# A change to a kernel

A Trainium2 kernel in raw Bass. Each change is traced through the code before it is run; then its result is given, and at the end why.

## The inputs

From the reference program:

~~~python
kernel_name = 'mk_seq_postln_d1_jaxref_r4_1cc643'
_drawn_inputs = setup_inputs
def setup_inputs(seed: int=0):
    np.random.seed(seed)
    _w = jnp.asarray
    def _L0_attn_setup():
        import jax, jax.numpy as jnp
        import numpy as np
        B, T, C = (4, 512, 256)
        H = 16
        D = C // H
        key = jax.random.key(seed)
        k1, k2, k3, k4, k5 = jax.random.split(key, 5)
        s = 0.02
        return {'x': jax.random.normal(k1, (B, T, C), dtype=jnp.float32), 'Wqkv': jax.random.normal(k2, (C, 3 * C), dtype=jnp.float32) * s, 'bqkv': jnp.zeros((3 * C,), dtype=jnp.float32), 'Wout': jax.random.normal(k3, (C, C), dtype=jnp.float32) * s, 'bout': jnp.zeros((C,), dtype=jnp.float32)}
    _L0_attn_in = _L0_attn_setup()
    def _L0_ffn_setup():
        import jax, jax.numpy as jnp
        import numpy as np
        D_IN, D_HID = (256, 1024)
        def _ternary(key, shape):
            return jax.random.randint(key, shape, -1, 2).astype(jnp.float32)
        def _tlin(x, w, s):
            return jnp.einsum('bsi,oi->bso', x, w) * s
        key = jax.random.key(seed)
        ks = jax.random.split(key, 12)
        inv = lambda fan: 1.0 / np.sqrt(fan).astype(np.float32)
        return {'x': jax.random.normal(ks[0], (4, 512, D_IN), dtype=jnp.float32), 'w1_w': _ternary(ks[1], (D_HID, D_IN)), 'w1_s': jax.random.uniform(ks[2], (D_HID,), dtype=jnp.float32) * inv(D_IN), 'w2_w': _ternary(ks[3], (D_HID, D_IN)), 'w2_s': jax.random.uniform(ks[4], (D_HID,), dtype=jnp.float32) * inv(D_IN), 'h1_w': _ternary(ks[5], (D_HID, D_HID)), 'h1_s': jax.random.uniform(ks[6], (D_HID,), dtype=jnp.float32) * inv(D_HID), 'h2_w': _ternary(ks[7], (D_HID, D_HID)), 'h2_s': jax.random.uniform(ks[8], (D_HID,), dtype=jnp.float32) * inv(D_HID), 'w3_w': _ternary(ks[9], (D_IN, D_HID)), 'w3_s': jax.random.uniform(ks[10], (D_IN,), dtype=jnp.float32) * inv(D_HID)}
    _L0_ffn_in = _L0_ffn_setup()
    _d = {'L0_attn_x': _L0_attn_in['x'], 'L0_attn_Wqkv': _L0_attn_in['Wqkv'], 'L0_attn_bqkv': _L0_attn_in['bqkv'], 'L0_attn_Wout': _L0_attn_in['Wout'], 'L0_attn_bout': _L0_attn_in['bout'], 'L0_ffn_w1_w': _L0_ffn_in['w1_w'], 'L0_ffn_w1_s': _L0_ffn_in['w1_s'], 'L0_ffn_w2_w': _L0_ffn_in['w2_w'], 'L0_ffn_w2_s': _L0_ffn_in['w2_s'], 'L0_ffn_h1_w': _L0_ffn_in['h1_w'], 'L0_ffn_h1_s': _L0_ffn_in['h1_s'], 'L0_ffn_h2_w': _L0_ffn_in['h2_w'], 'L0_ffn_h2_s': _L0_ffn_in['h2_s'], 'L0_ffn_w3_w': _L0_ffn_in['w3_w'], 'L0_ffn_w3_s': _L0_ffn_in['w3_s']}
    _x0 = _d['L0_attn_x']
    _d['L0_attn_x'] = jax.random.normal(jax.random.fold_in(jax.random.key(seed), 1), (16, 512, 256), dtype=_x0.dtype)
    del _x0
    return _d
def setup_inputs(seed=0):
    import zlib
    import numpy as np
    out = dict(_drawn_inputs(seed))
    spreads = {'L0_attn_bqkv': (0.0, 0.1), 'L0_attn_bout': (0.0, 0.1)}
    factors = {'L0_attn_Wqkv': 4.786,
     'L0_ffn_w1_w': 8.0,
     'L0_ffn_w1_s': 8.0,
     'L0_ffn_w2_w': 8.0,
     'L0_ffn_w2_s': 8.0,
     'L0_ffn_h1_w': 8.0,
     'L0_ffn_h1_s': 8.0,
     'L0_ffn_h2_w': 8.0,
     'L0_ffn_h2_s': 8.0,
     'L0_ffn_w3_w': 8.0,
     'L0_ffn_w3_s': 8.0}
    for name, (base, spread) in spreads.items():
        noise = np.random.default_rng([zlib.crc32(name.encode()), seed]).standard_normal(out[name].shape)
        drawn = base * np.exp(spread * noise) if base else spread * noise
        out[name] = jnp.asarray(drawn.astype(out[name].dtype))
    for name, factor in factors.items():
        out[name] = (out[name] * factor).astype(out[name].dtype)
    return out
~~~

## The kernel

This version passes the check below. Parts that the changes do not touch are left out, as marked.

~~~python
from contextlib import ExitStack
import numpy as np
import concourse.bass as bass
from concourse import mybir
F32 = mybir.dt.float32
F32R = mybir.dt.float32r
BF16 = mybir.dt.bfloat16
I32 = mybir.dt.int32
ACT = mybir.ActivationFunctionType
ALU = mybir.AluOpType
AX_X = mybir.AxisListType.X
P = 128
B, T, C = 16, 512, 256
H = 16
D = C // H
HID = 1024
SCALE = float(D) ** -0.5
# ... lines 18 to 20 left out
CB = C // P
KB = HID // P
TB = T // P
HALF = T // 2
# ... lines 25 to 32 stand in the diff
def plan_iteration():
# ... lines 34 to 96 stand in the diff
        n = 2 if kind == "den_turn" else 1 if (kind, off, args) in BANKED else 0
        for m in range(n):
            key = (kind, off, args + (m,)) if kind == "den_turn" else (kind, off, args)
# ... lines 100 to 102 left out
BANKS = ring_banks()
def steps_of(i):
    return [s for s in STEPS if i is None or 0 <= i + s[1] < B]
def over(nc, base, name, shape, dt):
    return nc.alloc_sbuf_tensor_at(name, shape, dt, offset=base)
def build(nc, x, xT, w_qk, w_v, w_out, w_ffn, cols_in, b_out, s3, out):
    with ExitStack() as ctx:
        def sb(name, shape, dt=F32):
            return ctx.enter_context(nc.sbuf_tensor(name, shape, dt))
        def psum(name, shape):
            return ctx.enter_context(nc.psum_tensor(name, shape, F32))
        def sem(name):
            return ctx.enter_context(nc.semaphore(name))
        def dram(name, shape):
            return nc.dram_tensor(name, shape, F32, kind="Internal").ap()
        W1 = sb("W1", [P, CB, HID], F32R)
        W2 = sb("W2", [P, CB, HID], F32R)
# ... lines 120 to 122 left out
        FFN = (W1, W2, H1, H2, W3)
        Wqk = sb("Wqk", [P, CB, NG, P])
        Wv = sb("Wv", [P, CB, C])
        Wout = sb("Wout", [P, CB, C])
        Qs = sb("Qs", [P, 2, PAIRS, T], F32R)
        Ks = sb("Ks", [P, 2, PAIRS, T], F32R)
        Vo = sb("Vo", [P, TB, H, VW])
# ... lines 130 to 156 stand in the diff
        b_tot = sb("b_tot", [P, C])
        s3b = sb("s3b", [P, C])
        cols = sb("cols", [P, 40])
        bqk_c, bv_c = cols[:, 0:NG], cols[:, 4:6]
# ... lines 161 to 167 stand in the diff
        lowmax = sb("lowmax", [P, 16])
        ones_c = sb("ones_c", [P, 1])
        flag = sb("flag", [1, 1], I32)
        pS = psum("pS", [P, 2, T])
        pM = psum("pM", [P, 2, T])
# ... lines 173 to 188 stand in the diff
        qk_lo, m_done, nm_lo_done, gated, ffn_full, h_lo = map(sem, ("qk_lo", "m_done", "nm_lo_done", "gated", "ffn_full", "h_lo"))
        x1_lo, rc_done, o_norm, ln1, ln2 = map(sem, ("x1_lo", "rc_done", "o_norm", "ln1", "ln2"))
        mask_done, x_lo, xr_ready, ln1_pow, ln2_pow = map(sem, ("mask_done", "x_lo", "xr_ready", "ln1_pow", "ln2_pow"))
# ... lines 192 to 198 stand in the diff
        def held(eng):
            eng.sem_inc(passed, 1)
        def pipeline(eng, body):
            for i in (-1, 0, 1, 2):
# ... lines 203 to 212 stand in the diff
            return T - kt * P
        def m_cols(t):
            return (t + 1) * P
        block = ctx.enter_context(nc.Block())
        @block.sync
        def _(sp):
# ... lines 219 to 224 stand in the diff
            sp.dma_start(s3b[:], s3.rearrange("(a n) -> a n", a=1).broadcast_to([P, C])).then_inc(params_in, 16)
            def move(i, steps):
# ... lines 227 to 235 stand in the diff
                        need(sp, ln1, b * LN1)
                        held(sp)
                        sp.dma_start(xr[:], x[bass.ds(b, 1)].rearrange("a (t p) c -> p (a t) c", p=P)).then_inc(x_in, 16)
# ... lines 239 to 273 stand in the diff
                        held(sp)
                        if g == 0:
                            need(sp, y_ready, b * 2)
                        held(sp)
                        for j in range(G):
                            at = 64 * (g % 2) + D * j
                            sp.dma_start(Oc[at:at + D, g // 2], Osb[32 * j:32 * j + D]).then_inc(o_moved, 16)
                        sp.dma_start(den_d[g * G:(g + 1) * G], Osb[D:P:32, :]).then_inc(o_moved, 16)
                    elif kind == "den":
# ... lines 283 to 289 stand in the diff
                        half, = a
                        sp.wait_ge(ln2, b * LN2 + 6 * half + 6)
# ... lines 292 to 294 left out
            for i in (-1, 0, 1, 2):
                move(i, steps_of(i))
                if i == -1:
                    sp.wait_ge(raw_in, 16 * len(FFN))
                    for w, r in zip(FFN, raw):
# ... lines 300 to 306 stand in the diff
        def _(pool):
            nc.gpsimd.memset(ident[:], 0.0).then_inc(consts, 1)
            nc.gpsimd.memset(mask[:], 0.0).then_inc(consts, 1)
            nc.gpsimd.memset(sel[:], 1.0).then_inc(consts, 1)
# ... lines 311 to 314 left out
            nc.gpsimd.affine_select(out=ident[:], in_=ident[:], compare_op=ALU.not_equal, fill=1.0, base=0,
                                    pattern=[[-1, P]], channel_multiplier=1).then_inc(consts, 1)
            tri = mask[:, T - P:T]
            nc.gpsimd.affine_select(out=tri, in_=tri, compare_op=ALU.is_ge, fill=NEG, base=0,
                                    pattern=[[-1, P]], channel_multiplier=1).then_inc(consts, 1)
# ... lines 320 to 341 stand in the diff
                            pool.wait_ge(setup_v, 4)
# ... lines 343 to 355 left out
        def _(act):
            for w, r in zip(w_ffn, raw):
                act.dma_start(r, w).then_inc(raw_in, 16)
            def work(i, steps):
                for kind, off, a in steps:
                    b = i + off
# ... lines 362 to 384 stand in the diff
                        kt, = a
                        act.wait_ge(v_ready, b * TB + kt + 1)
# ... lines 387 to 392 left out
                    elif kind == "o_out":
# ... lines 394 to 396 left out
                        if g == 0:
                            need(act, r_ready, b * CB)
                        nc.scalar.activation(Osb[:], pO[:], ACT.Copy).then_inc(o_out, 1)
# ... lines 400 to 446 stand in the diff
            dve.wait_ge(setup_t, 1)
            nc.vector.tensor_tensor(b_tot[:], pM[:, 0, 0:C], b_tot[:], ALU.add).then_inc(setup_v, 1)
            def weight_bits():
                dve.wait_ge(weights_in, 16 * len(FFN))
# ... lines 451 to 458 stand in the diff
                        done += 1
                        dve.wait_ge(setup_v, done)
                        nc.vector.tensor_reduce(lowmax[:, n:n + 1], low[:, 0:m], AX_X, ALU.max).then_inc(setup_v, 1)
# ... lines 462 to 467 left out
            def work(i, steps):
                for kind, off, a in steps:
                    b = i + off
# ... lines 471 to 489 stand in the diff
                        dve.wait_ge(qk_hi, b * NG + g + 1)
                        nc.vector.scalar_tensor_tensor(
                            out=c_lo[:], in0=ring[:, BANKS[kind, off, a]], scalar=bqk_c[:, g:g + 1],
                            in1=c_hi[:].bitcast(F32), op0=ALU.add, op1=ALU.subtract).then_inc(qk_lo, 1)
                    elif kind == "x1_turn":
                        c, = a
# ... lines 496 to 527 stand in the diff
                            nc.vector.tensor_tensor(Oc[:, m], Oc[:, m], ring[:, BANKS[kind, off, (m,)]],
                                                    ALU.mult).then_inc(o_norm, 1)
# ... lines 530 to 584 left out
            for i in (-1, 0, 1, 2):
                work(i, steps_of(i))
                if i == 0:
# ... lines 588 to 602 stand in the diff
                "y": lambda half: (ln1, LN1, 2 * half + 1),
                "x1_turn": lambda c: (x1_lo, CB, c + 1),
# ... lines 605 to 607 left out
            def iteration(i, steps, taken, general):
# ... lines 609 to 616 left out
                def parts(w, act):
                    return (w.bitcast(F32), act.bitcast(F32)) if general else (w, act)
                for kind, off, a in steps:
                    b = i + off
                    if kind == "exp":
# ... lines 622 to 652 stand in the diff
                        n = e_cols(kt)
                        if kt == 0:
# ... lines 655 to 694 left out
                    elif kind == "x1_turn":
                        c, = a
                        pe.wait_ge(ln1, (b + 1) * LN1)
                        to = bank(kind, off, a)
# ... lines 699 to 727 stand in the diff
                    elif kind == "ffn_out":
                        half, = a
# ... lines 730 to 736 stand in the diff
                                    mm = nc.tensor.matmul(to[:, t * C:(t + 1) * C], x_part, w,
                                                          start=(k == 0 and m == 0), stop=(k == KB - 1 and m == 1))
                        mm.then_inc(f_ready, 1)
                for n, (kind, off, a) in taken.items():
                    taken[n] = (kind, off - 1, a)
            def ffn_iterations(taken, general):
                for i in (1, 2):
# ... lines 744 to 761 stand in the diff
            has_low_bits = pe.value_load(flag[0:1, 0:1], min_val=0, max_val=1 << 20)
# ... lines 763 to 798 left out
~~~

## The check

Each version is built for the chip and then run in the instruction-level simulator with its race detector on. The run must end, and the outputs must be finite and agree with the reference within bounds. A version can fail by a data race, a semaphore race, a deadlock, NaN or inf, wrong values, a read of memory that it has not written, or a refusal by the build. The simulator fills memory that was never written with NaN and refuses most reads of bytes that still belong to an earlier tile.

## Change 1, to the kernel above

~~~diff
--- before.py
+++ after.py
@@ -25,8 +25,9 @@
 G = 4
 NG = H // G
 PAIRS = G // 2
-SROWS = 3 * D
-EROWS = SROWS + 2
+PARTS = 4
+SROWS = PARTS * D
+NM_ROWS = 32 + G
 VW = D + 1
 NP_BUF = 4
 MISC = 3
@@ -34,63 +35,83 @@
     steps = []
     def add(kind, off, *args):
         steps.append((kind, off, args))
-    late_hi = []
-    for g in range(NG):
-        maxes = [(g + 1, t, p) for t in reversed(range(TB)) for p in range(PAIRS)] if g + 1 < NG else []
+    def exps(g, between):
+        e = 0
         for kt in range(TB):
             for p in range(PAIRS):
                 add("exp", 0, g, kt, p)
-                for _ in range([2, 1, 1, 0][kt] if p == 0 else [1, 2, 1, 0][kt]):
-                    if maxes:
-                        add("max", 0, *maxes.pop(0))
-            if late_hi:
-                add("ffn_hi", -1, late_hi.pop(0))
+                steps.extend(between.get(e, []))
+                e += 1
             if kt:
                 add("pv", 0, g, kt - 1)
-        if g + 1 < NG:
-            add("neg_max", 0, g + 1)
-        if g == 0:
-            for c in range(CB):
-                add("x1_turn", -1, c)
-        add("gate", -1, 2 * g)
-        add("up", -1, 2 * g)
-        add("gate", -1, 2 * g + 1)
+    def last_pv(g):
         add("pv", 0, g, TB - 1)
         add("o_out", 0, g)
-        add("up", -1, 2 * g + 1)
-        late_hi = [2 * g, 2 * g + 1]
         if g + 2 < NG:
             add("stack", 0, g + 2)
-        if g == 2:
-            add("load_x", 0)
-            add("load_xT", 1)
-    for j in late_hi:
-        add("ffn_hi", -1, j)
+        else:
+            add("stack", 1, g - 2)
+    def hidden(layer, off, half, after):
+        for j in range(KB):
+            add(layer, off, half, j)
+            steps.extend(after.get(j, []))
+    def maxes(off, g):
+        return [("max", off, (g, t, p)) for t in reversed(range(TB)) for p in range(PAIRS)]
+    def gated(off, half, first, at):
+        between = {}
+        for e, n in at:
+            between.setdefault(e, []).append(("gu", off, (half, n)))
+            if n:
+                between[e].append(("ffn_hi", off, (half, n - 1)))
+        for e, more in first.items():
+            between[e] = more + between.get(e, [])
+        return between
+    m = maxes(0, 1)
+    exps(0, {e: [m[e]] for e in range(4)})
+    add("h2", -2, 1, 0)
+    last_pv(0)
+    steps.append(m[4])
+    for j in range(1, KB):
+        add("h2", -2, 1, j)
+        steps.extend({1: [m[5]], 2: [m[6]], 3: [m[7]], 5: [("neg_max", 0, (1,))]}.get(j, []))
+    add("qk", 0, 3)
+    add("ffn_out", -2, 1)
+    add("ln1", -1)
+    add("load_xT", 1)
+    m = maxes(0, 2)
+    exps(1, gated(-1, 0, {0: [("x1_turn", -1, (0,))], 1: [("x1_turn", -1, (1,))], 2: [("ln2", -2, (1,))]},
+                  [(2, 0), (3, 1), (4, 2), (4, 3), (5, 4), (6, 5), (6, 6), (7, 7)]))
+    add("load_x", 0)
+    steps.append(m[0])
+    add("ffn_hi", -1, 0, KB - 1)
+    last_pv(1)
+    steps.extend([m[1], m[2]])
+    hidden("h1", -1, 0, {0: [m[3]], 1: [m[4]], 2: [m[5]], 3: [m[6]], 4: [m[7]], 5: [("neg_max", 0, (2,))]})
+    m = maxes(0, 3)
+    exps(2, {e: [m[e]] for e in range(4)})
+    add("h2", -1, 0, 0)
+    last_pv(2)
+    steps.append(m[4])
+    for j in range(1, KB):
+        add("h2", -1, 0, j)
+        steps.extend({1: [m[5]], 2: [m[6]], 3: [m[7], ("qk", 1, (0,))], 5: [("neg_max", 0, (3,))]}.get(j, []))
+    add("qk", 1, 1)
+    add("ffn_out", -1, 0)
+    m = maxes(1, 0)
+    exps(3, gated(-1, 1, {2: [("ln2", -1, (0,))]},
+                  [(0, 0), (1, 1), (2, 2), (3, 3), (4, 4), (5, 5), (6, 6), (7, 7)]))
+    steps.append(m[0])
+    add("ffn_hi", -1, 1, KB - 1)
+    last_pv(3)
     add("den", 0)
-    extras = {
-        1: [("qk", 1, (0,))], 2: [("v", 1, (0,))], 3: [("v", 1, (1,))], 4: [("v", 1, (2,))],
-        5: [("qk", 1, (1,)), ("stack", 1, (0,))], 6: [("v", 1, (3,))],
-        8: [("den_turn", 0, ())], 9: [("qk", 1, (2,)), ("stack", 1, (1,))],
-        10: [("y", 0, (0,))], 11: [("y", 0, (1,))], 12: [("ln1_stats", 0, ())], 13: [("qk", 1, (3,))],
-        17: [("ffn_out", -1, (0,))], 19: [("ln2", -1, (0,))],
-        20: [("max", 1, (0, 3, 0))], 21: [("max", 1, (0, 3, 1))], 22: [("max", 1, (0, 2, 0))],
-        23: [("max", 1, (0, 2, 1))], 24: [("max", 1, (0, 1, 0))], 25: [("max", 1, (0, 1, 1))],
-        26: [("max", 1, (0, 0, 0))], 27: [("max", 1, (0, 0, 1))], 29: [("neg_max", 1, (0,))],
-    }
-    u = 0
-    for half in range(2):
-        for layer in ("h1", "h2"):
-            for j in range(KB):
-                add(layer, -1, half, j)
-                steps.extend(extras.get(u, []))
-                u += 1
-    add("ffn_out", -1, 1)
-    add("ln1", 0)
-    add("ln2", -1, 1)
+    add("qk", 1, 2)
+    hidden("h1", -1, 1, {0: [m[1], ("v", 1, (0,))], 1: [m[2], ("v", 1, (1,))], 2: [m[3], ("v", 1, (2,))],
+                         3: [m[4], m[5], ("v", 1, (3,))], 4: [m[6], m[7]], 5: [("neg_max", 1, (0,))],
+                         6: [("den_turn", 0, ())], 7: [("y", 0, (0,)), ("y", 0, (1,)), ("ln1_stats", 0, ())]})
     return steps
 STEPS = plan_iteration()
 BANKED = [s for s in STEPS if s[0] in
-          ("qk", "v", "gate", "up", "h1", "h2", "ffn_out", "y", "x1_turn", "neg_max")]
+          ("qk", "v", "gu", "h1", "h2", "ffn_out", "y", "x1_turn", "neg_max")]
 def ring_banks():
     at, banks = 0, {}
     for kind, off, args in STEPS:
@@ -130,27 +151,25 @@
         Osb = sb("Osb", [P, T])
         Oc = sb("Oc", [P, CB, T])
         low_at = nc.sbuf_base
-        Xhi = sb("Xhi", [P, KB, T], F32R)
-        low = over(nc, low_at, "low_bits", [P, KB * T], I32)
-        Xlo = sb("Xlo", [P, KB, T], F32R)
+        Xhi = sb("Xhi", [P, KB, HALF], F32R)
+        low = over(nc, low_at, "low_bits", [P, 2 * KB * HALF], I32)
+        Xlo = sb("Xlo", [P, KB, HALF], F32R)
+        Yhi = sb("Yhi", [P, KB, HALF], F32R)
+        Ylo = sb("Ylo", [P, KB, HALF], F32R)
         x1Thi = sb("x1Thi", [P, CB, T], F32R)
         x1Tlo = sb("x1Tlo", [P, CB, T], F32R)
-        full = sb("full", [P, 2, T])
+        full_g = sb("full_g", [P, 2, HALF])
+        full_h = sb("full_h", [P, 2, HALF])
         xr = sb("xr", [P, TB, C])
         x1 = sb("x1", [P, TB, C])
         z = sb("z", [P, 2, C])
-        py_at = nc.sbuf_base
         probs = sb("probs", [P, NP_BUF, 2, T])
-        Yhi = over(nc, py_at, "Yhi", [P, KB, HALF], F32R)
-        Ylo = over(nc, py_at + KB * HALF * 4, "Ylo", [P, KB, HALF], F32R)
-        ct_at = nc.sbuf_base
+        c_at = nc.sbuf_base
         c_hi = sb("c_hi", [P, T], F32R)
+        th = over(nc, c_at, "th", [P, 2, HALF], F32)
         c_lo = sb("c_lo", [P, T], F32R)
-        th = over(nc, ct_at, "th", [P, T], F32)
-        xn_at = nc.sbuf_base
         xTs = sb("xTs", [P, CB, T])
-        nm_hi = over(nc, xn_at, "nm_hi", [G, T], F32R)
-        nm_lo = over(nc, xn_at + T * 4, "nm_lo", [G, T], F32R)
+        nm = sb("nm", [NM_ROWS, T], F32R)
         mask = sb("mask", [P, T], BF16)
         ident = sb("ident", [P, P])
         sel = sb("sel", [H, CB, P])
@@ -161,7 +180,6 @@
         s1_c, s2_c, sh1_c, sh2_c = (cols[:, 8 * n:8 * n + 8] for n in (1, 2, 3, 4))
         mx = sb("mx", [P, TB, G])
         dn = sb("dn", [P, H * T // P])
-        rc = sb("rc", [P, H * T // P])
         st1, mv1, rs1 = sb("st1", [P, TB, 6]), sb("mv1", [P, TB, 2]), sb("rs1", [P, TB])
         st2, mv2, rs2 = sb("st2", [P, 2, 6]), sb("mv2", [P, 2, 2]), sb("rs2", [P, 2])
         minus_half = sb("minus_half", [P, TB])
@@ -173,16 +191,16 @@
         pO = psum("pO", [P, T])
         ring = psum("ring", [P, MISC, T])
         raw = [dram(f"raw{n}", w.shape) for n, w in enumerate(w_ffn)]
-        qk_d = dram("qk_d", [2, NG, P, T])
-        nm_d = dram("nm_d", [2, G, T])
+        qk_d = dram("qk_d", [NG, P, PARTS, T])
         den_d = dram("den_d", [H, T])
         rec_d = dram("rec_d", [H, T])
         xT_in, x_in, params_in, raw_in, weights_in = map(sem, ("xT_in", "x_in", "params_in", "raw_in", "weights_in"))
-        qk_saved, nm_saved, nm_in, o_moved = map(sem, ("qk_saved", "nm_saved", "nm_in", "o_moved"))
+        const_rows, osb_set = sem("const_rows"), sem("osb_set")
+        qk_saved, nm_in, o_moved = map(sem, ("qk_saved", "nm_in", "o_moved"))
         stack_in = [sem("stack_in0"), sem("stack_in1")]
         den_in, rec_saved, rec_in, stored = map(sem, ("den_in", "rec_saved", "rec_in", "stored"))
         qk_ready, v_ready, e_ready, m_ready, pv_done = map(sem, ("qk_ready", "v_ready", "e_ready", "m_ready", "pv_done"))
-        nt_ready, xt_ready, g_ready, u_ready, h_ready = map(sem, ("nt_ready", "xt_ready", "g_ready", "u_ready", "h_ready"))
+        nt_ready, xt_ready, gu_ready, h_ready = map(sem, ("nt_ready", "xt_ready", "gu_ready", "h_ready"))
         f_ready, y_ready, r_ready = map(sem, ("f_ready", "y_ready", "r_ready"))
         qk_hi, exp_done, tanh_done, x_hi, h_full = map(sem, ("qk_hi", "exp_done", "tanh_done", "x_hi", "h_full"))
         o_out, nm_hi_done, x1_hi, v_copied = map(sem, ("o_out", "nm_hi_done", "x1_hi", "v_copied"))
@@ -192,7 +210,8 @@
         consts, setup_v, setup_t, passed = map(sem, ("consts", "setup_v", "setup_t", "passed"))
         LN1, LN2 = 7, 12
         N_PARAMS = 6
-        N_CONSTS = 10
+        SAVES = 16 * 5
+        N_CONSTS = 9
         def need(eng, s, n):
             if not (isinstance(n, int) and n <= 0):
                 eng.wait_ge(s, n)
@@ -203,10 +222,11 @@
                 body(i, steps_of(i))
             with eng.Fori(3, B - 1) as i:
                 body(i, steps_of(None))
-            for i in (B - 1, B):
+            for i in (B - 1, B, B + 1):
                 body(i, steps_of(i))
         def e_of(g, kt, p):
             return (g * TB + kt) * PAIRS + p
+        HEADS = NG * TB * G
         def u_of(kind, half, j):
             return (2 * half + (kind == "h2")) * KB + j
         def e_cols(kt):
@@ -219,6 +239,9 @@
             sp.dma_start(Wqk[:], w_qk.rearrange("(c p) g n -> p c g n", p=P)).then_inc(params_in, 16)
             sp.dma_start(cols[:], cols_in).then_inc(params_in, 16)
             sp.dma_start(xTs[:], xT[0].rearrange("(c p) t -> p c t", p=P)).then_inc(xT_in, 16)
+            sp.wait_ge(osb_set, 2)
+            for g in range(NG):
+                sp.dma_start(qk_d[g, :, PARTS - 1], Osb[:]).then_inc(const_rows, 16)
             sp.dma_start(Wv[:], w_v.rearrange("(c p) n -> p c n", p=P)).then_inc(params_in, 16)
             sp.dma_start(Wout[:], w_out.rearrange("(c p) n -> p c n", p=P)).then_inc(params_in, 16)
             sp.dma_start(b_tot[:], b_out.rearrange("(a n) -> a n", a=1).broadcast_to([P, C])).then_inc(params_in, 16)
@@ -227,9 +250,7 @@
                 for kind, off, a in steps:
                     b = i + off
                     if kind == "load_xT" and not (isinstance(b, int) and b == 0):
-                        sp.wait_ge(v_ready, b * TB)
-                        held(sp)
-                        sp.wait_ge(nm_saved, b * (NG * 32))
+                        sp.wait_ge(qk_ready, b * NG)
                         held(sp)
                         sp.dma_start(xTs[:], xT[bass.ds(b, 1)].rearrange("a (c p) t -> p (a c) t", p=P)).then_inc(xT_in, 16)
                     elif kind == "load_x":
@@ -239,35 +260,28 @@
                     elif kind == "qk":
                         g, = a
                         sp.wait_ge(qk_lo, b * NG + g + 1)
-                        sp.dma_start(qk_d[0, g], c_hi[:].bitcast(F32)).then_inc(qk_saved, 16)
-                        sp.dma_start(qk_d[1, g], c_lo[:].bitcast(F32)).then_inc(qk_saved, 16)
+                        for part, src, rows in ((0, c_hi, slice(0, P)), (1, c_hi, slice(0, G * D)), (1, c_lo, slice(G * D, P)),
+                                                (2, c_lo, slice(0, G * D)), (2, c_hi, slice(G * D, P))):
+                            sp.dma_start(qk_d[g, rows, part], src[rows].bitcast(F32)).then_inc(qk_saved, 16)
                     elif kind == "stack":
                         g, = a
                         slot = g % 2
-                        sp.wait_ge(qk_saved, (b * NG + g + 1) * 32)
+                        sp.wait_ge(qk_saved, (b * NG + g + 1) * SAVES)
                         held(sp)
-                        need(sp, e_ready, b * (NG * TB * PAIRS) + (g - 1) * TB * PAIRS)
-                        if g == 0 and isinstance(b, int) and b == 0:
-                            sp.wait_ge(consts, N_CONSTS)
-                        if g == 1 and isinstance(b, int) and b == 0:
-                            sp.wait_ge(consts, N_CONSTS)
-                        for dst, qk, parts in ((Qs, 0, (0, 1, 0)), (Ks, 1, (0, 0, 1))):
-                            for s in range(2):
-                                for r, part in enumerate(parts):
-                                    rows = qk_d[part, g, qk * G * D:(qk + 1) * G * D].rearrange(
-                                        "(p s d) n -> s d p n", p=PAIRS, s=2)[s]
-                                    at = 64 * s + r * D
-                                    sp.dma_start(dst[at:at + D, slot].bitcast(F32), rows).then_inc(stack_in[slot], 16)
+                        need(sp, e_ready, b * HEADS + (g - 1) * TB * G)
+                        if g < 2 and isinstance(b, int) and b == 0:
+                            sp.wait_ge(const_rows, 16 * NG)
+                        held(sp)
+                        for dst, qk in ((Qs, 0), (Ks, 1)):
+                            rows = qk_d[g, qk * G * D:(qk + 1) * G * D].rearrange("(p s d) r n -> (s d r) p n", p=PAIRS, s=2)
+                            sp.dma_start(dst[:, slot].bitcast(F32), rows).then_inc(stack_in[slot], 16)
                     elif kind == "neg_max":
                         g, = a
                         sp.wait_ge(nm_lo_done, b * NG + g + 1)
-                        sp.dma_start(nm_d[0], nm_hi[:].bitcast(F32)).then_inc(nm_saved, 16)
-                        sp.dma_start(nm_d[1], nm_lo[:].bitcast(F32)).then_inc(nm_saved, 16)
-                        sp.wait_ge(nm_saved, (b * NG + g + 1) * 32)
-                        for s in range(2):
-                            at = 64 * s + SROWS
-                            sp.dma_start(Qs[at:at + 2, g % 2].bitcast(F32),
-                                         nm_d.rearrange("h (p s) n -> s h p n", s=2)[s]).then_inc(nm_in, 16)
+                        for j in range(G):
+                            at = 64 * (j % 2) + PARTS - 1
+                            sp.dma_start(Qs[at:at + PARTS + 1:PARTS, g % 2, j // 2].bitcast(F32),
+                                         nm[j:NM_ROWS:32].bitcast(F32)).then_inc(nm_in, 16)
                     elif kind == "o_out":
                         g, = a
                         sp.wait_ge(o_out, b * NG + g + 1)
@@ -283,7 +297,7 @@
                         sp.wait_ge(o_moved, (b + 1) * (NG * 80))
                         sp.dma_start(dn[:], den_d.rearrange("h (c n) -> (h c) n", n=H * T // P)).then_inc(den_in, 16)
                         sp.wait_ge(rc_done, b + 1)
-                        sp.dma_start(rec_d.rearrange("h (c n) -> (h c) n", n=H * T // P), rc[:]).then_inc(rec_saved, 16)
+                        sp.dma_start(rec_d.rearrange("h (c n) -> (h c) n", n=H * T // P), dn[:]).then_inc(rec_saved, 16)
                         sp.wait_ge(rec_saved, (b + 1) * 16)
                         sp.dma_start(Osb[0:H], rec_d).then_inc(rec_in, 16)
                     elif kind == "ln2":
@@ -300,7 +314,7 @@
                         sp.dma_start(w[:].bitcast(F32), r.rearrange("(k p) n -> p k n", p=P)).then_inc(weights_in, 16)
             with sp.Fori(3, B - 1) as i:
                 move(i, steps_of(None))
-            for i in (B - 1, B):
+            for i in (B - 1, B, B + 1):
                 move(i, steps_of(i))
             sp.wait_ge(stored, B * 32)
         @block.gpsimd
@@ -320,22 +334,21 @@
             heads = sel[:].rearrange("h c (e d) -> h (c e) d", d=D)
             nc.gpsimd.affine_select(out=heads, in_=heads, compare_op=ALU.is_equal, fill=0.0, base=0,
                                     pattern=[[-1, H], [0, D]], channel_multiplier=1).then_inc(consts, 1)
-            nc.gpsimd.memset(Ks[:].bitcast(F32), 1.0).then_inc(consts, 1)
             def work(i, steps):
                 for kind, off, a in steps:
                     b = i + off
                     if kind == "exp":
                         g, kt, p = a
                         e = e_of(g, kt, p)
-                        pool.wait_ge(exp_done, b * (NG * TB * PAIRS) + e + 1)
+                        pool.wait_ge(exp_done, b * HEADS + 2 * e + 2)
                         held(pool)
                         tri_p = probs[:, e % NP_BUF, :, 0:P]
                         nc.gpsimd.affine_select(out=tri_p, in_=tri_p, compare_op=ALU.is_ge, fill=0.0, base=0,
                                                 pattern=[[0, 2], [1, P]], channel_multiplier=-1).then_inc(mask_done, 1)
                     elif kind == "ffn_hi":
-                        j, = a
-                        pool.wait_ge(x_hi, b * KB + j + 1)
-                        nc.gpsimd.tensor_tensor(Xlo[:, j], full[:, j % 2], Xhi[:, j].bitcast(F32),
+                        half, j = a
+                        pool.wait_ge(x_hi, b * (2 * KB) + half * KB + j + 1)
+                        nc.gpsimd.tensor_tensor(Xlo[:, j], full_g[:, j % 2], Xhi[:, j].bitcast(F32),
                                                 ALU.subtract).then_inc(x_lo, 1)
                     elif kind == "load_x":
                         if isinstance(b, int) and b == 0:
@@ -362,23 +375,22 @@
                     if kind == "exp":
                         g, kt, p = a
                         e, n = e_of(g, kt, p), e_cols(kt)
-                        act.wait_ge(e_ready, b * (NG * TB * PAIRS) + e + 1)
                         need(act, pv_done, b * (NG * TB) + g * TB + kt - 1)
-                        nc.scalar.activation(probs[:, e % NP_BUF, :, 0:n], pS[:, :, 0:n], ACT.Exp,
-                                             scale=SCALE).then_inc(exp_done, 1)
+                        for s in range(2):
+                            act.wait_ge(e_ready, b * HEADS + 2 * e + s + 1)
+                            nc.scalar.activation(probs[:, e % NP_BUF, s, 0:n], pS[:, s, 0:n], ACT.Exp,
+                                                 scale=SCALE).then_inc(exp_done, 1)
                     elif kind == "neg_max":
                         g, = a
                         act.wait_ge(nt_ready, b * NG + g + 1)
-                        need(act, nm_saved, (b * NG + g) * 32)
-                        act.wait_ge(v_ready, (b + 1) * TB)
-                        nc.scalar.activation(nm_hi[:], ring[0:G, BANKS[kind, off, a]], ACT.Identity,
+                        need(act, nm_in, (b * NG + g) * 64)
+                        nc.scalar.activation(nm[:], ring[0:NM_ROWS, BANKS[kind, off, a]], ACT.Identity,
                                              scale=-1.0).then_inc(nm_hi_done, 1)
                     elif kind == "qk":
                         g, = a
                         act.wait_ge(qk_ready, b * NG + g + 1)
-                        need(act, qk_saved, (b * NG + g) * 32)
-                        if g == 0 and i is not None:
-                            need(act, ffn_full, (b - 1) * KB)
+                        need(act, qk_saved, (b * NG + g) * SAVES)
+                        need(act, ffn_full, (b - 2) * (2 * KB) + KB if g < 2 else (b - 1) * (2 * KB))
                         nc.scalar.activation(c_hi[:], ring[:, BANKS[kind, off, a]], ACT.Identity,
                                              bias=bqk_c[:, g:g + 1]).then_inc(qk_hi, 1)
                     elif kind == "v":
@@ -400,47 +412,47 @@
                     elif kind == "x1_turn":
                         c, = a
                         act.wait_ge(xt_ready, b * CB + c + 1)
-                        need(act, u_ready, b * KB)
+                        need(act, gu_ready, b * (2 * KB))
                         nc.scalar.activation(x1Thi[:, c], ring[:, BANKS[kind, off, a]], ACT.Copy).then_inc(x1_hi, 1)
-                    elif kind == "gate":
-                        j, = a
-                        act.wait_ge(g_ready, b * KB + j + 1)
-                        need(act, ffn_full, b * KB + j)
+                    elif kind == "gu":
+                        half, j = a
+                        n = half * KB + j
+                        act.wait_ge(gu_ready, b * (2 * KB) + n + 1)
+                        need(act, ffn_full, b * (2 * KB) + n - 1)
                         if j == 0:
-                            act.wait_ge(qk_saved, (b + 2 if not isinstance(b, int) else min(b + 2, B)) * (NG * 32))
-                        nc.scalar.activation(th[:], ring[:, BANKS[kind, off, a]], ACT.Tanh,
+                            groups = (b + 2) * NG + 2 * half
+                            act.wait_ge(qk_saved, (min(groups, B * NG) if isinstance(b, int) else groups) * SAVES)
+                        nc.scalar.activation(th[:, j % 2], ring[:, BANKS[kind, off, a], 0:HALF], ACT.Tanh,
                                              scale=s1_c[:, j:j + 1]).then_inc(tanh_done, 1)
                     elif kind == "ffn_hi":
-                        j, = a
-                        act.wait_ge(ffn_full, b * KB + j + 1)
-                        need(act, f_ready, b * 2)
-                        nc.scalar.activation(Xhi[:, j], full[:, j % 2], ACT.Copy).then_inc(x_hi, 1)
+                        half, j = a
+                        act.wait_ge(ffn_full, b * (2 * KB) + half * KB + j + 1)
+                        need(act, f_ready, b * 2 + half)
+                        nc.scalar.activation(Xhi[:, j], full_g[:, j % 2], ACT.Copy).then_inc(x_hi, 1)
                     elif kind in ("h1", "h2"):
                         half, j = a
                         u = u_of(kind, half, j)
                         act.wait_ge(h_ready, b * 32 + u + 1)
-                        if u < 2:
-                            act.wait_ge(x_lo, (b + 1) * KB)
-                        else:
-                            act.wait_ge(h_lo, b * 32 + u - 1)
-                        if u == 0:
-                            act.wait_ge(pv_done, (b + 2 if not isinstance(b, int) else min(b + 2, B)) * (NG * TB))
+                        need(act, h_lo, b * 32 + u - 1)
                         src = ring[:, BANKS[kind, off, a], 0:HALF]
                         if kind == "h1":
                             hi, sc = Yhi[:, j], sh1_c[:, j:j + 1]
                         else:
-                            hi, sc = Xhi[:, j, half * HALF:(half + 1) * HALF], sh2_c[:, j:j + 1]
+                            hi, sc = Xhi[:, j], sh2_c[:, j:j + 1]
                         nc.scalar.activation(hi, src, ACT.Gelu, scale=sc)
-                        nc.scalar.activation(full[:, u % 2, 0:HALF], src, ACT.Gelu, scale=sc).then_inc(h_full, 1)
+                        nc.scalar.activation(full_h[:, u % 2], src, ACT.Gelu, scale=sc).then_inc(h_full, 1)
             pipeline(act, work)
         @block.vector
         def _(dve):
-            nc.vector.memset(pO[:], 0.0).then_inc(setup_v, 1)
+            nc.vector.memset(Osb[0:G * D], 0.0).then_inc(osb_set, 1)
+            nc.vector.memset(Osb[G * D:P], 1.0).then_inc(osb_set, 1)
+            nc.vector.memset(pO[:], 0.0)
+            nc.vector.memset(ring[:], 0.0).then_inc(setup_v, 1)
             dve.wait_ge(params_in, 16 * N_PARAMS)
             dve.wait_ge(consts, N_CONSTS)
             nc.vector.tensor_scalar(s1_c, s1_c, 0.5, None, ALU.mult).then_inc(setup_v, 1)
             for c in range(CB):
-                spread = nc.vector.tensor_scalar(full[:, c, 0:P], ident[:], 0.0, bv_c[:, c:c + 1], ALU.mult, ALU.add)
+                spread = nc.vector.tensor_scalar(full_g[:, c, 0:P], ident[:], 0.0, bv_c[:, c:c + 1], ALU.mult, ALU.add)
             spread.then_inc(setup_v, 1)
             dve.wait_ge(setup_v, 3)
             nc.vector.tensor_tensor(s2_c, s2_c, s1_c, ALU.mult)
@@ -451,8 +463,8 @@
                 n, done = 0, 4
                 for w in FFN:
                     words = w[:].bitcast(I32).rearrange("p k n -> p (k n)")
-                    for at in range(0, words.shape[1], KB * T):
-                        m = min(KB * T, words.shape[1] - at)
+                    for at in range(0, words.shape[1], 2 * KB * HALF):
+                        m = min(2 * KB * HALF, words.shape[1] - at)
                         dve.wait_ge(setup_v, done)
                         nc.vector.tensor_scalar(low[:, 0:m], words[:, at:at + m], LOW_BITS, None,
                                                 ALU.bitwise_and).then_inc(setup_v, 1)
@@ -471,19 +483,20 @@
                     if kind == "max":
                         g, t, p = a
                         n = m_cols(t)
-                        dve.wait_ge(m_ready, b * (NG * TB * PAIRS) + (g * TB + TB - 1 - t) * PAIRS + p + 1)
+                        nth = b * HEADS + (g * TB + TB - 1 - t) * G + 2 * p
                         need(dve, nt_ready, b * NG + g)
-                        held(dve)
                         for s in range(2):
-                            rows = nc.vector.tensor_tensor_reduce(
+                            dve.wait_ge(m_ready, nth + s + 1)
+                            held(dve)
+                            nc.vector.tensor_tensor_reduce(
                                 pM[:, s, 0:n], pM[:, s, 0:n], mask[:, T - n:T], 1.0, NEG, ALU.add, ALU.max,
-                                mx[:, t, 2 * p + s:2 * p + s + 1])
-                        rows.then_inc(m_done, 1)
+                                mx[:, t, 2 * p + s:2 * p + s + 1]).then_inc(m_done, 1)
                     elif kind == "neg_max":
                         g, = a
                         dve.wait_ge(nm_hi_done, b * NG + g + 1)
                         nc.vector.scalar_tensor_tensor(
-                            out=nm_lo[:], in0=ring[0:G, BANKS[kind, off, a]], scalar=-1.0, in1=nm_hi[:].bitcast(F32),
+                            out=nm[32:NM_ROWS], in0=ring[32:NM_ROWS, BANKS[kind, off, a]], scalar=-1.0,
+                            in1=nm[32:NM_ROWS].bitcast(F32),
                             op0=ALU.mult, op1=ALU.subtract).then_inc(nm_lo_done, 1)
                     elif kind == "qk":
                         g, = a
@@ -496,32 +509,28 @@
                         dve.wait_ge(x1_hi, b * CB + c + 1)
                         nc.vector.tensor_tensor(x1Tlo[:, c], ring[:, BANKS[kind, off, a]], x1Thi[:, c].bitcast(F32),
                                                 ALU.subtract).then_inc(x1_lo, 1)
-                    elif kind == "up":
-                        j, = a
-                        dve.wait_ge(tanh_done, b * KB + j + 1)
-                        dve.wait_ge(u_ready, b * KB + j + 1)
-                        nc.vector.scalar_tensor_tensor(out=th[:], in0=th[:], scalar=1.0, in1=ring[:, BANKS[kind, off, a]],
+                    elif kind == "gu":
+                        half, j = a
+                        n = b * (2 * KB) + half * KB + j
+                        gate, up = (ring[:, BANKS[kind, off, a], m * HALF:(m + 1) * HALF] for m in range(2))
+                        dve.wait_ge(tanh_done, n + 1)
+                        nc.vector.scalar_tensor_tensor(out=th[:, j % 2], in0=th[:, j % 2], scalar=1.0, in1=up,
                                                        op0=ALU.add, op1=ALU.mult).then_inc(gated, 1)
-                        dve.wait_ge(gated, b * KB + j + 1)
-                        if j >= 2:
-                            dve.wait_ge(x_lo, b * KB + j - 1)
-                        nc.vector.scalar_tensor_tensor(out=full[:, j % 2], in0=ring[:, BANKS["gate", off, a]],
-                                                       scalar=s2_c[:, j:j + 1], in1=th[:],
+                        dve.wait_ge(gated, n + 1)
+                        need(dve, x_lo, n - 1)
+                        nc.vector.scalar_tensor_tensor(out=full_g[:, j % 2], in0=gate,
+                                                       scalar=s2_c[:, j:j + 1], in1=th[:, j % 2],
                                                        op0=ALU.mult, op1=ALU.mult).then_inc(ffn_full, 1)
                     elif kind in ("h1", "h2"):
                         half, j = a
                         u = u_of(kind, half, j)
                         dve.wait_ge(h_full, b * 32 + u + 1)
-                        if kind == "h1":
-                            hi, lo = Yhi[:, j], Ylo[:, j]
-                        else:
-                            hi, lo = (X[:, j, half * HALF:(half + 1) * HALF] for X in (Xhi, Xlo))
-                        nc.vector.tensor_tensor(lo, full[:, u % 2, 0:HALF], hi.bitcast(F32),
-                                                ALU.subtract).then_inc(h_lo, 1)
+                        hi, lo = (Yhi[:, j], Ylo[:, j]) if kind == "h1" else (Xhi[:, j], Xlo[:, j])
+                        nc.vector.tensor_tensor(lo, full_h[:, u % 2], hi.bitcast(F32), ALU.subtract).then_inc(h_lo, 1)
                     elif kind == "den":
                         dve.wait_ge(den_in, (b + 1) * 16)
                         need(dve, rec_saved, b * 16)
-                        nc.vector.reciprocal(rc[:], dn[:]).then_inc(rc_done, 1)
+                        nc.vector.reciprocal(dn[:], dn[:]).then_inc(rc_done, 1)
                     elif kind == "den_turn":
                         for m in range(CB):
                             dve.wait_ge(r_ready, b * CB + m + 1)
@@ -588,15 +597,14 @@
                     weight_bits()
             with dve.Fori(3, B - 1) as i:
                 work(i, steps_of(None))
-            for i in (B - 1, B):
+            for i in (B - 1, B, B + 1):
                 work(i, steps_of(i))
         @block.tensor
         def _(pe):
             RELEASE = {
                 "qk": lambda g: (qk_lo, NG, g + 1),
                 "v": lambda kt: (v_copied, TB, kt + 1),
-                "gate": lambda j: (ffn_full, KB, j + 1),
-                "up": lambda j: (gated, KB, j + 1),
+                "gu": lambda half, j: (ffn_full, 2 * KB, half * KB + j + 1),
                 "h1": lambda half, j: (h_full, 32, u_of("h1", half, j) + 1),
                 "h2": lambda half, j: (h_full, 32, u_of("h2", half, j) + 1),
                 "ffn_out": lambda half: (ln2, LN2, 6 * half + 1),
@@ -622,31 +630,31 @@
                         g, kt, p = a
                         n, slot = e_cols(kt), g % 2
                         if kt == 0 and p == 0:
-                            pe.wait_ge(nm_in, (b * NG + g + 1) * 32)
-                        need(pe, exp_done, b * (NG * TB * PAIRS) + e_of(g, kt, p))
+                            pe.wait_ge(nm_in, (b * NG + g + 1) * 64)
                         for s in range(2):
-                            rows = slice(64 * s, 64 * s + EROWS)
-                            mm = nc.tensor.matmul(pS[:, s, 0:n], Ks[rows, slot, p, kt * P:(kt + 1) * P],
-                                                  Qs[rows, slot, p, kt * P:T], start=True, stop=True)
-                        mm.then_inc(e_ready, 1)
+                            need(pe, exp_done, b * HEADS + 2 * e_of(g, kt, p) + s - 1)
+                            rows = slice(SROWS * s, SROWS * (s + 1))
+                            nc.tensor.matmul(pS[:, s, 0:n], Ks[rows, slot, p, kt * P:(kt + 1) * P],
+                                             Qs[rows, slot, p, kt * P:T], start=True, stop=True).then_inc(e_ready, 1)
                     elif kind == "max":
                         g, t, p = a
                         n, slot = m_cols(t), g % 2
-                        nth = b * (NG * TB * PAIRS) + (g * TB + TB - 1 - t) * PAIRS + p
+                        nth = b * HEADS + (g * TB + TB - 1 - t) * G + 2 * p
                         if t == TB - 1 and p == 0:
-                            pe.wait_ge(stack_in[slot], (b * 2 + g // 2 + 1) * 192)
-                        need(pe, m_done, nth)
+                            pe.wait_ge(stack_in[slot], (b * 2 + g // 2 + 1) * 32)
                         for s in range(2):
-                            rows = slice(64 * s, 64 * s + SROWS)
-                            mm = nc.tensor.matmul(pM[:, s, 0:n], Qs[rows, slot, p, t * P:(t + 1) * P],
-                                                  Ks[rows, slot, p, 0:n], start=True, stop=True)
-                        mm.then_inc(m_ready, 1)
+                            need(pe, m_done, nth + s - 1)
+                            rows = slice(SROWS * s, SROWS * (s + 1))
+                            nc.tensor.matmul(pM[:, s, 0:n], Qs[rows, slot, p, t * P:(t + 1) * P],
+                                             Ks[rows, slot, p, 0:n], start=True, stop=True).then_inc(m_ready, 1)
                     elif kind == "neg_max":
                         g, = a
-                        pe.wait_ge(m_done, b * (NG * TB * PAIRS) + (g + 1) * TB * PAIRS)
+                        pe.wait_ge(m_done, b * HEADS + (g + 1) * TB * G)
                         to = bank(kind, off, a)
                         for t in range(TB):
-                            mm = nc.tensor.transpose(to[0:G, t * P:(t + 1) * P], mx[:, t], ident[:])
+                            for at in (0, 32):
+                                mm = nc.tensor.matmul(to[at:at + G, t * P:(t + 1) * P], mx[:, t], ident[:],
+                                                      start=True, stop=True)
                         mm.then_inc(nt_ready, 1)
                     elif kind == "pv":
                         g, kt = a
@@ -699,29 +707,30 @@
                         for t in range(TB):
                             mm = nc.tensor.transpose(to[:, t * P:(t + 1) * P], x1[:, t, c * P:(c + 1) * P], ident[:])
                         mm.then_inc(xt_ready, 1)
-                    elif kind in ("gate", "up"):
-                        j, = a
-                        W, done = (W1, g_ready) if kind == "gate" else (W2, u_ready)
+                    elif kind == "gu":
+                        half, j = a
                         pe.wait_ge(x1_lo, (b + 1) * CB)
+                        tok = slice(half * HALF, (half + 1) * HALF)
                         to = bank(kind, off, a)
-                        for c in range(CB):
-                            for X in (x1Thi, x1Tlo):
-                                w, x_part = parts(W[:, c, j * P:(j + 1) * P], X[:, c])
-                                mm = nc.tensor.matmul(to, w, x_part, start=(c == 0 and X is x1Thi),
-                                                      stop=(c == CB - 1 and X is x1Tlo))
-                        mm.then_inc(done, 1)
+                        for n, W in enumerate((W1, W2)):
+                            for c in range(CB):
+                                for X in (x1Thi, x1Tlo):
+                                    w, x_part = parts(W[:, c, j * P:(j + 1) * P], X[:, c, tok])
+                                    mm = nc.tensor.matmul(to[:, n * HALF:(n + 1) * HALF], w, x_part,
+                                                          start=(c == 0 and X is x1Thi),
+                                                          stop=(c == CB - 1 and X is x1Tlo))
+                        mm.then_inc(gu_ready, 1)
                     elif kind in ("h1", "h2"):
                         half, j = a
                         W, src = (H1, (Xhi, Xlo)) if kind == "h1" else (H2, (Yhi, Ylo))
-                        tok = slice(half * HALF, (half + 1) * HALF) if kind == "h1" else slice(0, HALF)
                         if kind == "h1":
-                            pe.wait_ge(x_lo, (b + 1) * KB)
+                            pe.wait_ge(x_lo, b * (2 * KB) + (half + 1) * KB)
                         else:
                             pe.wait_ge(h_lo, b * 32 + half * 16 + KB)
                         to = bank(kind, off, a)[:, 0:HALF]
                         for k in range(KB):
                             for m, X in enumerate(src):
-                                w, x_part = parts(W[:, k, j * P:(j + 1) * P], X[:, k, tok])
+                                w, x_part = parts(W[:, k, j * P:(j + 1) * P], X[:, k])
                                 mm = nc.tensor.matmul(to, w, x_part, start=(k == 0 and m == 0),
                                                       stop=(k == KB - 1 and m == 1))
                         mm.then_inc(h_ready, 1)
@@ -730,7 +739,7 @@
                         pe.wait_ge(h_lo, b * 32 + half * 16 + 2 * KB)
                         to = bank(kind, off, a)
                         for t in range(2):
-                            tok = slice((2 * half + t) * P, (2 * half + t + 1) * P)
+                            tok = slice(t * P, (t + 1) * P)
                             for k in range(KB):
                                 for m, X in enumerate((Xhi, Xlo)):
                                     w, x_part = parts(W3[:, k], X[:, k, tok])
@@ -744,18 +753,18 @@
                     iteration(i, steps_of(i), taken, general)
                 with pe.Fori(3, B - 1) as i:
                     iteration(i, steps_of(None), taken, general)
-                for i in (B - 1, B):
+                for i in (B - 1, B, B + 1):
                     iteration(i, steps_of(i), taken, general)
             pe.wait_ge(params_in, 16 * N_PARAMS)
             pe.wait_ge(setup_v, 3)
             for c in range(CB):
-                mm = nc.tensor.matmul(pM[:, 0, 0:C], full[:, c, 0:P], Wout[:, c], start=(c == 0), stop=(c == CB - 1))
+                mm = nc.tensor.matmul(pM[:, 0, 0:C], full_g[:, c, 0:P], Wout[:, c], start=(c == 0), stop=(c == CB - 1))
             mm.then_inc(setup_t, 1)
             pe.wait_ge(setup_v, 4)
             taken = {}
             for i in (-1, 0):
                 iteration(i, steps_of(i), taken, False)
-            chunks = sum(-(-w.shape[1] * w.shape[2] // (KB * T)) for w in FFN)
+            chunks = sum(-(-w.shape[1] * w.shape[2] // (2 * KB * HALF)) for w in FFN)
             pe.wait_ge(setup_v, 4 + 2 * chunks + 1)
             nc.tensor.matmul(pM[0:1, 0, 0:1], lowmax[:, 15:16], ones_c[:], start=True, stop=True).then_inc(setup_t, 1)
             pe.wait_ge(setup_v, 4 + 2 * chunks + 2)
~~~

### Trace

1. Diff, hunk by hunk.
 - Constants: `PARTS = 4`, `SROWS = 64`, `NM_ROWS = 36`; `EROWS` goes.
 - `plan_iteration`: new step order, new kind `gu`, FFN second half at offset -2, `ln1` at -1, `stack` issued from `last_pv`.
 - Buffers: X and Y pairs at `[P, KB, HALF]`, `full_g`/`full_h`, `th` over `c_hi`, own `nm`; `rc` goes.
 - DRAM: `qk_d` becomes `[NG, P, PARTS, T]`; `nm_d` goes.
 - Semaphores: `const_rows`, `osb_set`, `gu_ready` in; `nm_saved`, `g_ready`, `u_ready` out.
 - Loops gain iteration `B + 1`.
 - SP: constant rows, five saves per group, two stack DMAs, four `nm` DMAs, `dn` stored.
 - Pool: loses the `Ks` memset; counts change.
 - ACT and DVE: per-head `exp` and `max`, `gu`, half-width hidden layers, `Osb` and `ring` memsets.
 - PE: per-head waits, `neg_max` as matmuls at partitions 0 and 32, `gu`, half-token slices.

2. Does SBUF still fit?
 - The five FFN weights take 88 KiB; Wqk, Wv and Wout 8; Qs and Ks 16; Vo 4352 bytes. That is 119,040 bytes.
 - Osb and Oc add 6 KiB, X and Y 32, x1T 8, full_g and full_h 4, xr, x1 and z 10, probs 16, c_hi and c_lo 4, xTs 4, nm 2. These 86 KiB bring it to 207,104.
 - mask 1024, ident 512, sel 1024, b_tot and s3b 2048 give 211,712.
 - The small tensors add 784, or 928 when each is rounded to 32 bytes. The total is at most 212,640.
 - The Trainium skill puts usable space at about 208 KiB, that is 212,992. It fits by a narrow margin.

3. Is the overlay `low` still inside X? It has 2*8*256 = 4096 words, 16 KiB, over Xhi (8 KiB) and Xlo (8 KiB). It is used after i = 0, while the first `ffn_hi` has b = 0 at i = 1. The chunk size is 4096 as before, so the setup counts agree.

4. Does the stacked layout give the right products?
 - A row of `qk_d[g]` is `(p s d)`, with `r` below it. `(s d r)` steps T for r, 4T for d and 64T for s, so it merges into one 128-row dimension. Partition = 64s + 4d + r.
 - Parts for Q are hi, hi, lo, 0. Parts for K are hi, lo, hi, 1.
 - The 0 and 1 come from `Osb[0:G * D]` and `Osb[G * D:P]`, copied after `sp.wait_ge(osb_set, 2)`.
 - The slice `at:at + PARTS + 1:PARTS` takes rows 3 and 7 of half s. `nm[j:NM_ROWS:32]` takes rows j and j+32; for j = 3, rows 3 and 35. Both meet ones in Ks, so the hi and lo parts of the negated maximum are added. The layout is sound.

5. Are the `neg_max` operands written and legal? ACT reads `ring[0:NM_ROWS]`, including rows 4 to 31, which no `neg_max` matmul names; the new `ring` memset fills them. DVE takes one PSUM input at partition 32 and one SBUF input at partition 32. The matmul outputs start at 0 and 32, which are legal column positions.

6. Do the stack thresholds match their increments? One group issues five saves, so `SAVES` = 80. A stack issues two DMAs, and PE waits for 32 times the use count of the slot. For b = 0, g = 0 the `e_ready` threshold is -16 and is skipped; for g = 1 it is 0 and is skipped. For b = 1, g = 0 it is 48, which covers group 2 of the item before. The numbers agree.

7. Does the save for a group precede its stack on SP? `move` walks `steps` in order, and its `stack` branch begins with `sp.wait_ge(qk_saved, (b * NG + g + 1) * SAVES)`. The only increments of `qk_saved` are the DMAs in the `qk` branch of the same SP stream. So every `qk` entry must stand before its `stack` entry. The four stacks are:
 - `last_pv(0)` adds `stack 0 (2)`. Its save, `qk 1 (2)`, stood in the iteration before.
 - `last_pv(1)` adds `stack 0 (3)`. `add("qk", 0, 3)` stands earlier in the same iteration.
 - `last_pv(2)`: g + 2 = 4 is not below NG, so the else branch adds `("stack", 1, (0,))`.
 - `last_pv(3)` adds `("stack", 1, (1,))`. `add("qk", 1, 1)` stands before it.

8. Where is the `qk` for offset 1, group 0? It appears only in the dictionary `3: [m[7], ("qk", 1, (0,))]`, inside the `h2` loop for half 0. That loop follows `last_pv(2)`. The stack therefore precedes its own save. `steps_of` only filters the list and never sorts it.

9. First trip by hand, i = -1, keeping offset 1 only.
 - The list begins `load_xT 1`, `stack 1 (0)`, then `qk 1 (0)`, `qk 1 (1)`, the eight maxes of group 0 among `stack 1 (1)` and `qk 1 (2)`, and the four `v` steps.
 - SP skips `load_xT` because b == 0.
 - SP reaches `stack` with b = 0, g = 0 and waits `qk_saved >= (0 + 0 + 1) * 80 = 80`.
 - Nothing has incremented `qk_saved`; its value is 0. The five saves that would raise it stand behind this wait.

10. Can another engine free SP? ACT, DVE, Pool and PE never increment `qk_saved`; all `act.dma_start` lines printed raise `raw_in`. PE computes qk (0,0), ACT fills `c_hi` and DVE fills `c_lo`, raising `qk_lo` to 1. For qk (0,1) ACT has `need(act, qk_saved, (b * NG + g) * SAVES)` = 80 and stops. PE stops at its first `max` on `stack_in[0] >= 32`. Every path ends at SP's wait.

11. Could anything fail before this?
 - The `Osb` memsets are waited on by SP before its reads.
 - The `ring` memset carries `setup_v`, and PE enters the iterations after `setup_v >= 4`.
 - `pO` is memset without its own increment, but the `ring` memset follows it on VectorE, and no `pv` runs before the hang.
 - The setup matmul reads `full_g[:, c, 0:P]`, written under that name before `setup_v` 3.
 - `Ks` and `Qs` are untouched, since no stack is issued.
 No earlier race or unwritten read appears on this short stretch.

12. The later places matter less. `gu` puts gate and up in the two halves of one 512-column bank, each group opened and closed in turn. `ffn_full` releases that bank after the last read. Neither is reached.

13. Weighing: the order of `stack 1 (0)` before `qk 1 (0)` blocks SP in its very first iteration on every schedule. Space is tight but fits, and the operands look legal. The forecast is a hang in iteration -1, with SP waiting for its own later DMAs.

Verdict before the run: it deadlocks (chance of passing: 3 in 100).

### Result

The version deadlocked.

~~~text
DeadlockException: Deadlock detected!
simulate(): machine quiescent with 42 timeline(s) still parked — deadlock:
  core 0 I-1596: parked on SemWait { wait: SyncWait { sync_type: semaphore, id: 107, ant_name: Some("qk_saved"), wait_mode: sem_ge_imm, wait_value: Some(80), wait_reg: None }, receive_overhead_ns: 8 }
  core 0 I-4144: parked on SemWait { wait: SyncWait { sync_type: semaphore, id: 128, ant_name: Some("qk_hi"), wait_mode: sem_ge_imm, wait_value: Some(2), wait_reg: None }, receive_overhead_ns: 7 }
  core 0 I-6784: parked on SemWait { wait: SyncWait { sync_type: semaphore, id: 110, ant_name: Some("stack_in0"), wait_mode: sem_ge_imm, wait_value: Some(32), wait_reg: None }, receive_overhead_ns: 29 }
[cut]
~~~

## Trying a fix

Steps 7 to 9 found this fault: `stack 1 (0)` from `last_pv(2)` precedes its save, hence `qk_saved` at 80 and `stack_in0` at 32. The parked `qk_hi` at 2 is VectorE behind the ACT wait of step 10. The message is cut. Repair: queue that stack after `("qk", 1, (0,))`, before group 0's first maximum.

~~~diff
--- before.py
+++ after.py
@@ -50,6 +50,6 @@
         if g + 2 < NG:
             add("stack", 0, g + 2)
-        else:
-            add("stack", 1, g - 2)
+        elif g + 1 == NG:
+            add("stack", 1, 1)
     def hidden(layer, off, half, after):
         for j in range(KB):
@@ -95,5 +95,5 @@
     for j in range(1, KB):
         add("h2", -1, 0, j)
-        steps.extend({1: [m[5]], 2: [m[6]], 3: [m[7], ("qk", 1, (0,))], 5: [("neg_max", 0, (3,))]}.get(j, []))
+        steps.extend({1: [m[5]], 2: [m[6]], 3: [m[7], ("qk", 1, (0,)), ("stack", 1, (0,))], 5: [("neg_max", 0, (3,))]}.get(j, []))
     add("qk", 1, 1)
     add("ffn_out", -1, 0)
~~~

SP now issues group 0's five saves before waiting for 80, so both stack DMAs can start and PE's wait for 32 can end. The slot is free by then, since `exps(2)` stands earlier, and no count, bank or buffer changes. The other three stacks already follow their saves. The remaining risk is a second fault in the unexercised FFN schedule or in left-out handlers, so a pass is likelier than not. Chance of passing: 66 in 100.

The patched version passed the check.

The pass confirms that the stack for the next item's group 0 was queued too early and that the FFN schedule runs to the end in the simulator; the patched version was not run on a chip. Only that stack moves, to directly after its save and still ahead of group 0's first maximum. This cures the fault and keeps the rest of the change. The two hunks were tested only together.

## Why change 1 failed

The rule comes from the code: SP walks `steps` in order, and only its own `qk` branch raises `qk_saved`, so a stack queued ahead of its save can never start. Before the change the plan kept that order: `("qk", 1, (0,))` stood at 1 and `("stack", 1, (0,))` at 5 of `extras`. A chip would hang too (not run): the wait has no other source of increments.

The trace in hindsight. Steps 7 to 10 decided it, and they hold. Step 1 is false in "FFN second half at offset -2": only `h2`, `ffn_out` and `ln2` of half 1 are there, while `gu`, `ffn_hi` and `h1` of half 1 are at -1. Nothing later used it. The sum in step 2 recounts to 212,640 bytes, but the shapes of H1, H2 and W3 rest on left-out lines. The build got through, so the space doubt is settled. The patched version passed with the layout and operands of steps 4 and 5 unchanged, and it ran the `gu` banks of step 12, which the failing version never reached.

To carry over. When a change reorders a static step list that one in-order queue walks, check for each step that waits on a semaphore raised only by that same queue that the raising step stands earlier, in the same iteration or in one before it. Start with the first iteration, where no older increments exist.
